# A change to a kernel

A Trainium2 kernel in raw Bass. Each change is traced through the code before it is run; then its result is given, and at the end why.

## The inputs

From the reference program:

~~~python
kernel_name = 'mk_prb_d1_jaxref_r8_7d2ec1'
~~~

The reference program's inputs, by name, type and shape:

~~~text
L0_attn_x: float32 [8, 512, 256]
L0_attn_Wq: float32 [256, 2048]
L0_attn_Wk: float32 [256, 512]
L0_attn_Wv: float32 [256, 512]
L0_attn_Wo: float32 [2048, 256]
L0_ffn_SU_ug: float32 [256]
L0_ffn_SU_dp: float32 [1024]
L0_ffn_Wscale_ug: float32 [2048]
L0_ffn_Wscale_dp: float32 [256]
L0_ffn_W_up: float32 [1024, 256]
L0_ffn_W_gate: float32 [1024, 256]
L0_ffn_W_down: float32 [256, 1024]
~~~

## The kernel

This version passes the check below. Parts that the changes do not touch are left out, as marked.

~~~python
import concourse.bass as bass
from concourse import mybir
from contextlib import ExitStack
import itertools
def attention_and_ffn_block(
    nc: bass.Bass,
    x: bass.AP,
    wq: bass.AP,
    wk: bass.AP,
    wv: bass.AP,
    wo: bass.AP,
    su_in: bass.AP,
    su_mid: bass.AP,
    scale_gate_up: bass.AP,
    scale_down: bass.AP,
    w_gate_up: bass.AP,
    w_down: bass.AP,
    cos: bass.AP,
    sin: bass.AP,
    hadamard: bass.AP,
    identity: bass.AP,
    out: bass.AP,
):
    fp32 = mybir.dt.float32
    f32r = mybir.dt.float32r
    i8 = mybir.dt.int8
    ALU = mybir.AluOpType
    ACT = mybir.ActivationFunctionType
    AX = mybir.AxisListType
    P = 128
    BATCH, T, C = x.shape
    NH, NKV, D = 32, 8, 64
    HALF = D // 2
    REP = NH // NKV
    CT = C // P
    TT = T // P
    F = w_down.shape[0]
    FT = F // P
    STEPS = NKV * TT
    EPS = 1e-5
    MASKED = -3.0e38
    KV_PER_TILE = P // HALF
    SIDES = NKV // KV_PER_TILE
    ROPE_JOBS = [("k", 0), ("q", 0), ("q", 1), ("q", 2), ("q", 3), ("q", 4), ("k", 1), ("q", 5), ("q", 6), ("q", 7)]
    JOBS = len(ROPE_JOBS)
    K_STACKED = 4 * 16
    Q_STACKED = REP * 2 * 16
    def job(kind, n):
        return ROPE_JOBS.index((kind, n))
# ... lines 50 to 64 stand in the diff
    WQ_SPLIT_SLOT = {2: 4, 8: 5, 12: 6, 16: 7}
    WO_SPLIT_SLOT = {4 * g + 5: g for g in range(2, NKV - 1)} | {31: NKV - 1}
    def rope_jobs(b, n, stage):
        return [(kind, m, b + ahead) for (kind, m, ahead), slots in ROPE_SLOTS.items()
# ... lines 69 to 76 stand in the diff
            found += [(kind, row, m, part) for kind, m, row in rope_jobs(b, n, part)]
# ... lines 78 to 90 stand in the diff
                if b and j == 1:
                    USES.append(("wo", b - 1, NKV - 1, 1))
        USES += [("v", b, 0, 0), ("v", b, 0, 1)]
        for u in range(UNITS):
            if u == UNITS - 1:
                USES += fillers(b, 2 * u)
            if u:
                USES.append(("t", b, 2 * u - 2, 0))
            if u < UNITS - 1:
                USES += fillers(b, 2 * u)
            USES += fillers(b, 2 * u + 1)
    USES.append(("wo", BATCH - 1, NKV - 1, 1))
    TURN = {what: u for u, what in enumerate(USES)}
    assert len(TURN) == len(USES)
    FILLED = list(itertools.accumulate(what[0] != "t" for what in USES))
    def place(*what):
        return TURN[what] % 2, FILLED[TURN[what]]
    def masks_upto(n):
        return n - n // TT
    MASKS = masks_upto(STEPS - 1)
    def stacked(b, g, semaphores, each):
        return semaphores[g % 2], (b * (NKV // 2) + g // 2 + 1) * each
    ctx = ExitStack()
    with ctx:
        def sb(name, shape, dt=fp32):
            return ctx.enter_context(nc.sbuf_tensor(name, shape, dt))
        def sem(name):
            return ctx.enter_context(nc.semaphore(name))
        with ExitStack() as prologue:
            wq_stage = prologue.enter_context(nc.sbuf_tensor("wq_stage", [P, 2, 2, CT, 2 * P], fp32))
            wo_stage = prologue.enter_context(nc.sbuf_tensor("wo_stage", [P, 2, 2, REP // 2, C], fp32))
            kv_stage = prologue.enter_context(nc.sbuf_tensor("kv_stage", [P, 2, CT, NKV * D], fp32))
        wq_ring = sb("wq_ring", [P, 2, 2, CT, 2 * P], f32r)
        wo_ring = sb("wo_ring", [P, 2, 2, REP // 2, C], f32r)
        wk_lo = sb("wk_lo", [P, CT, NKV * D], f32r)
        wv_lo = sb("wv_lo", [P, CT, NKV * D], f32r)
        wk_p = [sb("wk_hi", [P, CT, NKV * D], f32r), wk_lo]
        wv_p = [sb("wv_hi", [P, CT, NKV * D], f32r), wv_lo]
        wgu_p = [sb(f"wgu_{s}", [P, CT, 2 * F], f32r) for s in ("hi", "lo")]
        wd_p = [sb(f"wd_{s}", [P, FT, C], f32r) for s in ("hi", "lo")]
        wq_split_d = nc.dram_tensor("wq_split_d", [NKV, P, 2, CT, 2 * P], fp32).ap()
# ... lines 132 to 137 left out
        su_in_sb = sb("su_in_sb", [P, CT])
        su_mid_sb = sb("su_mid_sb", [P, FT])
        scale_gu_sb = sb("scale_gu_sb", [P, 2 * FT])
        x_in = sb("x_in", [P, TT, C])
        acc = sb("acc", [P, TT, C])
        stats = sb("stats", [P, TT, 6])
        moments = sb("moments", [P, TT, 2])
        spare = sb("spare", [P, 1])
        var_eps = sb("var_eps", [P, TT])
        std = sb("std", [P, TT])
        rstd = sb("rstd", [P, TT])
        xt_p = [sb(f"xt_{s}", [P, CT, T], f32r) for s in ("hi", "lo")]
        v_sb = sb("v_sb", [P, TT, NKV * D])
        prod = sb("prod", [P, 4, T])
        with ExitStack() as prologue:
            gu_stage = prologue.enter_context(nc.sbuf_tensor("gu_stage", [P, CT, 2 * F], fp32))
        v_step = sb("v_step", [P, TT - 1, NKV * D])
        staging_rest = sb("staging_rest", [P, CT * 2 * F - (TT - 1) * NKV * D])
# ... lines 156 to 166 left out
        xn = sb("xn", [P, TT, C])
# ... lines 168 to 175 left out
        S = ctx.enter_context(nc.psum_tensor("S", [P, 2, 2, 2, 2 * P], fp32))
# ... lines 177 to 201 left out
        wo_split = sem("wo_split")
# ... lines 203 to 252 left out
        o_copied = sem("o_copied")
# ... lines 254 to 264 left out
        def _(sp):
# ... lines 266 to 281 left out
            def load_wo(b, g):
# ... lines 283 to 288 left out
                if not b:
                    sp.dma_start(wo_stage[:, g % 2, 1, :, :], wo[g * 2 * P:(g + 1) * 2 * P, :].rearrange("(m p) c -> p m c", p=P)
# ... lines 291 to 315 left out
            for b in range(BATCH):
                def stack_k(n):
                    side, j = divmod(n, KV_PER_TILE)
                    wait_apart(sp, "sp", rotated, (b * JOBS + job("k", side) + 1) * 2)
                    if n >= 2:
                        wait_apart(sp, "sp", s_ready, b * STEPS + TT * (n - 1))
# ... lines 322 to 324 left out
                def stack_q(n):
                    wait_apart(sp, "sp", rotated, (b * JOBS + job("q", n) + 1) * 2)
                    if n >= 2:
                        wait_apart(sp, "sp", s_ready, b * STEPS + TT * (n - 1))
# ... lines 329 to 340 left out
                if b + 1 < BATCH:
# ... lines 342 to 348 left out
                for n in range(2, NKV):
# ... lines 350 to 353 left out
                        save_wo(0)
                        save_wo(1)
                        save_wq(4)
                    if n == (2 if b else 3):
                        load_wq(b, 6)
                    if n >= 3:
                        if not b and n >= 5:
                            save_wo(n - 3)
                        load_wo(b, n - 1)
                    if not b and n >= 3 and n <= 5:
                        save_wq(n + 2)
                    if n == 4:
                        load_wq(b, 7)
                    if 5 <= n <= 6 and b + 1 < BATCH:
                        load_wq(b + 1, n - 5)
                if not b:
                    save_wo(5)
                load_wo(b, 7)
                if b + 1 < BATCH:
                    if not b:
                        save_wo(6)
                    load_wo(b + 1, 0)
                    if not b:
                        save_wo(7)
                    load_wo(b + 1, 1)
                parts = [slice(0, 2), slice(2, 4)] if b + 1 < BATCH else [slice(0, 2), slice(2, 3), slice(3, 4)]
                for part, tiles_of_part in enumerate(parts):
                    wait_apart(sp, "sp", wo_added, (b + 1) * 2 * NKV + 2 * NKV - 1 + part)
                    sp.dma_start(out[b, :, :].rearrange("(t p) c -> p t c", p=P)[:, tiles_of_part, :],
                                 acc[:, tiles_of_part, :]).then_inc(out_stored, 16)
            sp.wait_ge(out_stored, 16 * (2 * BATCH + 2))
        @block.gpsimd
        def _(pool):
            pool.sem_inc(out_stored, 16)
            nc.gpsimd.memset(masked[:, :], MASKED).then_inc(const_done, 1)
            nc.gpsimd.memset(later_key[:, :, :], 1).then_inc(const_done, 1)
            pool.wait_ge(const_done, 2)
            nc.gpsimd.affine_select(out=later_key[:, :, :], in_=later_key[:, :, :], compare_op=ALU.is_gt,
                                    fill=0.0, base=0, pattern=[[0, REP], [1, P]],
                                    channel_multiplier=-1).then_inc(const_done, 1)
            pool.wait_ge(const_done, 3)
# ... lines 395 to 401 stand in the diff
                    pool.wait_ge(*stacked(row - 1, NKV + n - 2, q_stacked, Q_STACKED))
                if kind == "k" and (n or row):
                    prior, last = (row, KV_PER_TILE) if n else (row - 1, NKV)
                    for m in (2, 1):
                        pool.wait_ge(*stacked(prior, last - m, k_stacked, K_STACKED))
                pool.wait_ge(prod_done, row * 2 * JOBS + 2 * job(kind, n) + 2)
# ... lines 408 to 413 stand in the diff
            for level in range(3):
                src, dst = wd_stage[level % 2], wd_stage[(level + 1) % 2]
                h = 1 << level
                v_src = src.rearrange("p (a two h c) -> p a two (h c)", two=2, h=h, c=C)
                v_dst = dst.rearrange("p (a two h c) -> p a two (h c)", two=2, h=h, c=C)
                if level:
                    pool.wait_ge(butterfly, 2 * level)
                nc.gpsimd.tensor_tensor(v_dst[:, :, 0, :], v_src[:, :, 0, :], v_src[:, :, 1, :], ALU.add
                                        ).then_inc(butterfly, 1)
                nc.gpsimd.tensor_tensor(v_dst[:, :, 1, :], v_src[:, :, 0, :], v_src[:, :, 1, :], ALU.subtract
                                        ).then_inc(butterfly, 1)
                if not level:
                    rotate(0, "k", 0)
            for b in range(BATCH):
                def normalise(n):
                    wait_apart(pool, "pool", rinv_done, b * STEPS + n + 1)
                    e = e_sb[:, n % 2, :, :]
                    r = rinv[:, n % 2, :].rearrange("p (r o) -> p r o", o=1).to_broadcast([P, REP, P])
                    nc.gpsimd.tensor_tensor(e, e, r, ALU.mult).then_inc(norm_done, 1)
                def mask(n):
                    wait_apart(pool, "pool", t_copied, b * STEPS + n + 1)
                    if n >= 4:
                        pool.wait_ge(pv_done, b * STEPS + n - 3)
                    nc.gpsimd.affine_select(out=p_cur[:, n % 4, :, :], in_=pt_sb[:, n % 4, :, :], compare_op=ALU.is_ge,
                                            fill=0.0, base=0, pattern=[[0, REP], [1, P]],
                                            channel_multiplier=-1).then_inc(p_masked, 1)
                def value_step(i):
                    pool.wait_ge(v_done, b * TT + i + 1)
                    nc.gpsimd.tensor_tensor(v_step[:, i - 1, :], v_sb[:, i, :], v_sb[:, i - 1, :], ALU.subtract
                                            ).then_inc(v_stepped, 1)
                if not b:
                    rotate(b, "q", 0)
                rotate(b, "q", 1)
                pool.wait_ge(x_loaded, b * 16 + 16)
                wait_apart(pool, "pool", out_stored, 2 * b * 16 + 16)
                nc.gpsimd.tensor_copy(acc[:, :, :], x_in[:, :, :]).then_inc(acc_init, 1)
                rotate(b, "q", 2)
                for u in range(UNITS):
                    if u:
# ... lines 453 to 464 stand in the diff
                    for kind, m, row in rope_jobs(b, n, 2):
                        rotate(row, kind, m)
        @block.scalar
        def _(act):
            act.dma_start(had[:, :, :], hadamard.rearrange("s p n -> p s n")).then_inc(had_in, 16)
            act.dma_start(su_in_sb[:, :], su_in).then_inc(signs_in, 16)
            act.dma_start(su_mid_sb[:, :], su_mid).then_inc(signs_in, 16)
            act.dma_start(ident[:, :], identity).then_inc(ident_in, 16)
            act.dma_start(scale_gu_sb[:, :], scale_gate_up).then_inc(consts_in, 16)
            act.dma_start(rope_sb[:, 0, :], cos).then_inc(consts_in, 16)
            act.dma_start(rope_sb[:, 1, :], sin).then_inc(consts_in, 16)
            def deviation(row):
                act.wait_ge(var_done, row + 1)
                nc.scalar.activation(std[:, :], var_eps[:, :], ACT.Sqrt).then_inc(std_done, 1)
            def load_table(function):
                nc.scalar.activation(spare[:, :], ident[:, 0:1], function)
            def x_high(row, c):
                bank, filled = place("x", row, 0, c)
                act.wait_ge(proj_ready, filled)
                nc.scalar.activation(xt_p[0][:, c, :], PROJ[:, bank, :], ACT.Copy).then_inc(xt_hi_done, 1)
            def wq_high(m):
                act.wait_ge(wq_raw[m % 2], 16 * (m // 2 + 1))
                nc.scalar.activation(wq_ring[:, m % 2, 0, :, :], wq_stage[:, m % 2, 1, :, :], ACT.Copy, scale=D ** -0.5
                                     ).then_inc(wq_hi_done, 1)
            def wo_high(g):
                act.wait_ge(wo_raw[g % 2], 16 * (g // 2 + 1))
                nc.scalar.activation(wo_ring[:, g % 2, 0, :, :], wo_stage[:, g % 2, 1, :, :], ACT.Copy
                                     ).then_inc(wo_hi_done, 1)
            def fold_high(n):
                k, c = divmod(n, CT)
                act.wait_ge(fold_ready, n + 1)
                nc.scalar.activation(wgu_p[0][:, c, k * 512:(k + 1) * 512], S4[:, n % 4, :], ACT.Copy,
                                     scale=su_in_sb[:, c:c + 1]).then_inc(fold_hi, 1)
            deviation(0)
            act.wait_ge(ident_in, 16)
            load_table(ACT.Silu)
            act.wait_ge(wk_in, 16)
            nc.scalar.activation(wk_p[0][:, :, :], kv_stage[:, 0, :, :], ACT.Copy).then_inc(w_hi, 1)
            act.wait_ge(su_done, 2)
            fold_high(0)
            fold_high(1)
            x_high(0, 0)
            x_high(0, 1)
            wq_high(0)
            for n in range(CT, CT * 4):
# ... lines 510 to 518 left out
            for b in range(BATCH):
# ... lines 520 to 523 left out
                def silu(j):
                    bank, filled = place("gate", b, j, 0)
# ... lines 526 to 543 left out
                        src = PROJ[:, place("t", b, n, 0)[0], :].rearrange("p (r q) -> p r q", r=REP)
                    nc.scalar.activation(pt_sb[:, n % 4, :, :], src, ACT.Copy).then_inc(t_copied, 1)
                def o_copy(pair):
                    i = 2 * pair % TT
                    act.wait_ge(pv_done, b * STEPS + 2 * pair + 2)
                    for a in (1, 0):
                        nc.scalar.activation(o_half(0, i, a), O_half[a].rearrange("p s m q -> p m s q"), ACT.Copy
                                             ).then_inc(o_copied, 1)
                def h_high(j):
                    act.wait_ge(h_done, b * FT + j + 1)
                    if j >= 2:
                        act.wait_ge(down_done, b * FT + j - 1)
                    nc.scalar.activation(h_p[0][j % 2], h_sb[j % 2], ACT.Copy).then_inc(h_hi_done, 1)
                silu(0)
                if not b:
                    wq_high(1)
                h_high(0)
                silu(1)
                if not b:
                    for n in range(FT // 2):
                        wd_high(n)
                for j in range(2, FT):
                    h_high(j - 1)
                    silu(j)
                    if not b and j in (3, 5):
                        wo_high(j // 2 - 1)
                    if not b and j == 4:
                        wv_high()
                    if not b and j in WQ_SPLIT_IN_FFN:
                        wq_high(WQ_SPLIT_IN_FFN[j])
                h_high(FT - 1)
                if b + 1 < BATCH:
                    deviation(b + 1)
                load_table(ACT.Exp)
                v_copy(0)
                v_copy(1)
                def read_values(n):
                    for kind, row, m, part in fillers(b, n):
                        if kind == "v":
                            v_copy(part)
                for u in range(UNITS):
# ... lines 585 to 600 stand in the diff
                    if u < UNITS - 1:
                        exps(2 * u + 1)
                    if u == UNITS - 1 and b + 1 < BATCH:
                        load_table(ACT.Silu)
                    read_values(2 * u + 1)
                    if not b and 2 * u + 1 in WO_SPLIT_SLOT:
                        wo_high(WO_SPLIT_SLOT[2 * u + 1])
                    if u == UNITS - 1:
                        o_copy(u - 1)
        @block.vector
        def _(dve):
            def low(dst, full, high):
                return nc.vector.tensor_tensor(dst, full, high.bitcast(fp32), ALU.subtract)
            def low_scaled(dst, full, high):
                return nc.vector.scalar_tensor_tensor(out=dst, in0=full, scalar=D ** -0.5, in1=high.bitcast(fp32),
                                                      op0=ALU.mult, op1=ALU.subtract)
            dve.sem_inc(wo_added, 2 * NKV)
            def row_stats(row):
                dve.wait_ge(x_loaded, row * 16 + 16)
                for t in range(TT):
                    last = nc.vector.bn_stats(stats[:, t, :], x_in[:, t, :])
                last.then_inc(stats_done, 1)
                wait_apart(dve, "dve", stats_done, row + 1)
                for t in range(TT):
                    last = nc.vector.bn_aggr(moments[:, t, :], stats[:, t, :])
                last.then_inc(moments_done, 1)
                dve.wait_ge(moments_done, row + 1)
                nc.vector.tensor_scalar(var_eps[:, :], moments[:, :, 1], EPS, None, ALU.add).then_inc(var_done, 1)
            def row_rstd(row):
                dve.wait_ge(std_done, row + 1)
                nc.vector.reciprocal(rstd[:, :], std[:, :]).then_inc(rstd_done, 1)
            def row_normalised(row, t):
                dve.wait_ge(rstd_done, row + 1)
                nc.vector.tensor_scalar(xn[:, t, :], x_in[:, t, :], moments[:, t, 0:1], rstd[:, t:t + 1],
                                        ALU.subtract, ALU.mult).then_inc(xn_done, 1)
            def x_low(row, c):
                bank, _ = place("x", row, 0, c)
                dve.wait_ge(xt_hi_done, row * CT + c + 1)
                low(xt_p[1][:, c, :], PROJ[:, bank, :], xt_p[0][:, c, :]).then_inc(xt_done, 1)
            def products(row, kind, n, part):
                j = job(kind, n)
                bank, filled = place(kind, row, n, part)
                if part == 0 and (j or row):
                    dve.wait_ge(rotated, (row * JOBS + j) * 2)
                dve.wait_ge(proj_ready, filled)
                both = PROJ[:, bank, :].rearrange("p (a t) -> p a t", a=1).to_broadcast([P, 2, T])
                nc.vector.tensor_tensor(prod[:, 2 * part:2 * part + 2, :], both, rope_sb[:, :, :], ALU.mult
                                        ).then_inc(prod_done, 1)
            def o_low(row, pair, a):
                i = 2 * pair % TT
# ... lines 651 to 661 left out
            def wo_add(row, g, part):
                bank, filled = place("wo", row, g, part)
                k = 2 * g + part
                dve.wait_ge(proj_ready, filled)
                if k >= 2:
                    dve.wait_ge(wo_added, (row + 1) * 2 * NKV + k - 1)
                a = acc[:, 2 * part:2 * part + 2, :]
                nc.vector.tensor_tensor(a, PROJ[:, bank, :].rearrange("p (t c) -> p t c", t=2), a, ALU.add
                                        ).then_inc(wo_added, 1)
            def fold_low(n):
                k, c = divmod(n, CT)
# ... lines 673 to 680 left out
            for t in range(TT):
# ... lines 682 to 690 left out
            for c in range(CT):
                x_low(0, c)
# ... lines 693 to 696 left out
            products(0, "k", 0, 0)
            products(0, "k", 0, 1)
            fold_low(4)
            fold_low(5)
            products(0, "q", 0, 0)
            products(0, "q", 0, 1)
# ... lines 703 to 707 left out
            def wd_scale(n):
                dve.wait_ge(scale_d_in, 16)
                dve.wait_ge(fold_ready, CT * 4 + n + 1)
# ... lines 711 to 719 left out
            for b in range(BATCH):
                def hidden(j):
                    bank, filled = place("up", b, j, 0)
                    if j >= 2:
                        dve.wait_ge(h_split, b * FT + j - 1)
                    dve.wait_ge(silu_done, b * FT + j + 1)
                    dve.wait_ge(proj_ready, filled)
                    nc.vector.scalar_tensor_tensor(out=h_sb[j % 2], in0=PROJ[:, bank, :],
                                                   scalar=scale_gu_sb[:, 2 * j + 1:2 * j + 2], in1=silu_sb,
                                                   op0=ALU.mult, op1=ALU.mult).then_inc(h_done, 1)
                def h_low(j):
                    dve.wait_ge(h_hi_done, b * FT + j + 1)
                    low(h_p[1][j % 2], h_sb[j % 2], h_p[0][j % 2]).then_inc(h_split, 1)
                def fold(n):
                    wait_apart(dve, "dve", s_ready, b * STEPS + n + 1)
                    own = s_heads(n, 1)
                    if n % TT:
                        diagonal = S[:, n % 2, :, :, P // 2:P].rearrange("p b h (o k) -> p (b h) o k", o=1
                                                                         ).to_broadcast([P, REP, 2, P // 2])
                        nc.vector.copy_predicated(own.rearrange("p r (a k) -> p r a k", a=2),
                                                  diagonal_key[:, :, :].rearrange("p r (a k) -> p r a k", a=2), diagonal
                                                  ).then_inc(s_folded, 1)
                    else:
                        nothing = masked[:, :].rearrange("p (a k) -> p a k", a=1).to_broadcast([P, REP, P])
                        nc.vector.copy_predicated(own, later_key[:, :, :], nothing).then_inc(s_folded, 1)
                def fold_max(n):
                    own = s_heads(n, 1)
                    dve.wait_ge(s_folded, b * STEPS + n + 1)
                    nc.vector.tensor_reduce(negmax[:, n % 2, :], own, axis=AX.X, op=ALU.max, negate=True
                                            ).then_inc(max_done, 1)
                def inverse_sum(n):
                    dve.wait_ge(exp_done, b * STEPS + n + 1)
                    nc.vector.reciprocal(rinv[:, n % 2, :], rowsum[:, n % 2, :]).then_inc(rinv_done, 1)
                for j in HIDDEN_AFTER[0]:
                    if j:
                        h_low(j - 1)
                    hidden(j)
                    if b and not j:
                        o_low(b - 1, STEPS // 2 - 1, 1)
                        o_low(b - 1, STEPS // 2 - 1, 0)
                    elif b:
                        wo_add(b - 1, NKV - 1, 1)
                if not b:
                    wq_low(1)
                    for n in range(FT // 2):
                        wd_scale(n)
# ... lines 766 to 772 stand in the diff
                        products(b, "q", n, 1)
                    else:
                        h_low(j - 1)
                    hidden(j)
                    if not b:
                        if j in (2, 3, 5):
                            wd_low(j // 2 + j % 2)
                        if j == 4:
                            wv_low()
                        if j in (5, 6):
                            wo_low(j - 5)
                        if j in WQ_SPLIT_IN_FFN:
                            wq_low(WQ_SPLIT_IN_FFN[j])
                h_low(FT - 1)
                if b + 1 < BATCH:
                    row_stats(b + 1)
                dve.wait_ge(down_done, (b + 1) * FT)
                dve.wait_ge(acc_init, b + 1)
                nc.vector.tensor_tensor(acc[:, :, :], S4[:, :, 0:C], acc[:, :, :], ALU.add).then_inc(ffn_added, 1)
                dve.wait_ge(ffn_added, b + 1)
# ... lines 793 to 811 stand in the diff
                    for n in (2 * u, 2 * u + 1):
                        if not b and n in WQ_SPLIT_SLOT:
                            wq_low(WQ_SPLIT_SLOT[n])
                    if u < UNITS - 1:
                        inverse_sum(2 * u)
                    for n in (2 * u, 2 * u + 1):
                        if n == 1 and b + 1 < BATCH:
                            row_rstd(b + 1)
                        if n in NORMALISED_SLOTS and b + 1 < BATCH:
                            row_normalised(b + 1, NORMALISED_SLOTS.index(n))
                        if b == BATCH - 1 and n == 2 * UNITS - 1:
                            o_low(b, u - 1, 1)
                            o_low(b, u - 1, 0)
                        for kind, row, m, part in fillers(b, n):
                            if kind == "wo":
                                wo_add(row, m, part)
                            elif kind in ("q", "k"):
                                products(row, kind, m, part)
                    if not b and 2 * u + 1 in WO_SPLIT_SLOT:
                        wo_low(WO_SPLIT_SLOT[2 * u + 1])
            for t in range(2):
                bank, filled = place("wo", BATCH - 1, NKV - 1, 1)
                dve.wait_ge(proj_ready, filled + t)
                if not t:
                    dve.wait_ge(wo_added, (BATCH + 1) * 2 * NKV - 2)
                nc.vector.tensor_tensor(acc[:, 2 + t, :], PROJ[:, (bank + t) % 2, 0:C], acc[:, 2 + t, :], ALU.add
                                        ).then_inc(wo_added, 1)
        @block.tensor
        def _(pe):
            def three(dst, lhs, rhs, first=True, last=True):
                nc.tensor.matmul(dst, lhs[0], rhs[0], start=first, stop=False)
                nc.tensor.matmul(dst, lhs[0], rhs[1], start=False, stop=False)
                return nc.tensor.matmul(dst, lhs[1], rhs[0], start=False, stop=last)
            def has_read(u):
                what, row, n, part = USES[u]
                if what == "wo":
                    return wo_added, (row + 1) * 2 * NKV + 2 * n + part + 1
                if what == "x":
                    return xt_done, row * CT + part + 1
                if what == "t":
                    return t_copied, row * STEPS + n + 1
                if what == "v":
                    return v_done, row * TT + part + 1
                if what == "gate":
                    return silu_done, row * FT + n + 1
                if what == "up":
                    return h_done, row * FT + n + 1
                return prod_done, row * 2 * JOBS + 2 * job(what, n) + part + 1
            def bank(*what):
                u = TURN[what]
                if u >= 2:
                    pe.wait_ge(*has_read(u - 2))
                return PROJ[:, u % 2, :]
            def transposed_x(row, c):
                dst = bank("x", row, 0, c)
                for t in range(TT):
                    pe.wait_ge(xn_done, row * TT + t + 1)
                    last = nc.tensor.transpose(dst[:, t * P:(t + 1) * P], xn[:, t, c * P:(c + 1) * P], ident[:, :])
                last.then_inc(proj_ready, 1)
            def project(row, kind, n, part):
                dst = bank(kind, row, n, part)
                pe.wait_ge(xt_done, row * CT + CT)
                if kind == "q":
# ... lines 875 to 882 left out
                for c in range(CT):
                    last = three(dst, [a[:, c, col:col + P] for a in w], [a[:, c, :] for a in xt_p],
                                 c == 0, c == CT - 1)
                last.then_inc(proj_ready, 1)
            def project_out(row, g, part, apart=False):
                dst = bank("wo", row, g, part)
                pe.wait_ge(o_split, (row * STEPS + TT * g) // 2 + part + 1)
# ... lines 890 to 893 left out
                for t in range(2):
                    to = dst[:, t * C:(t + 1) * C]
                    if apart and t:
                        last.then_inc(proj_ready, 1)
                        u = TURN["wo", row, g, part]
# ... lines 899 to 905 left out
            def fold_gate_up(k):
                pe.wait_ge(gu_in[k], 16)
                for c in range(CT):
                    n = k * CT + c
                    if n >= 4:
                        pe.wait_ge(fold_lo, n - 3)
                    for cc in range(CT):
                        last = nc.tensor.matmul(S4[:, n % 4, :], had[:, c * cc, :], gu_stage[:, cc, k * 512:(k + 1) * 512],
                                                start=cc == 0, stop=cc == CT - 1)
# ... lines 915 to 922 left out
            for c in range(CT):
# ... lines 924 to 932 left out
            def down_weights():
                pe.wait_ge(butterfly, 6)
                pe.wait_ge(fold_lo, CT * 4)
# ... lines 936 to 938 left out
            for b in range(BATCH):
                def values(i):
# ... lines 941 to 943 left out
                    for c in range(CT):
                        last = three(dst, [a[:, c, i * P:(i + 1) * P] for a in xt_p], [a[:, c, :] for a in wv_p],
                                     c == 0, c == CT - 1)
                    last.then_inc(proj_ready, 1)
                def hidden(name, j):
                    col = (2 * j + (name == "up")) * P
                    dst = bank(name, b, j, 0)
                    if not b:
                        pe.wait_ge(fold_lo, CT * (j // 2 + 1))
                    for c in range(CT):
                        last = three(dst, [a[:, c, col:col + P] for a in wgu_p], [a[:, c, :] for a in xt_p],
                                     c == 0, c == CT - 1)
                    last.then_inc(proj_ready, 1)
                def down(j, tokens=range(TT)):
# ... lines 958 to 963 left out
                    if TT - 1 in tokens:
                        last.then_inc(down_done, 1)
                def scores(n):
                    g, i = divmod(n, TT)
# ... lines 968 to 1002 left out
                    return slice(a * HP, (a + 1) * HP)
                def values_own(row, pair):
                    pe.wait_ge(t_copied, row * STEPS + 2 * pair + 2)
                    pe.wait_ge(v_done, row * TT + min(2 * pair + 2, TT))
                    if pair:
                        pe.wait_ge(o_split, row * STEPS // 2 + pair)
                    for s in range(2):
                        g, i = divmod(2 * pair + s, TT)
                        heads = slice(g * D, (g + 1) * D)
                        for odd in range(2):
                            for a in range(2):
                                nc.tensor.matmul(O_half[a][odd * D:(odd + 1) * D, s, :, :], v_sb[side(a), max(i - 1, 0), heads],
                                                 pt_sb[side(a), (2 * pair + s) % 4, odd:REP:2, side(a)],
                                                 start=s == 0, stop=False)
                    pe.wait_ge(v_stepped, row * (TT - 1) + min(2 * pair + 1, TT - 1))
                    for s in range(2):
                        g, i = divmod(2 * pair + s, TT)
                        heads = slice(g * D, (g + 1) * D)
                        if i:
                            pe.wait_ge(p_masked, row * MASKS + masks_upto(2 * pair + s))
                            for odd in range(2):
                                for a in range(2):
                                    last = nc.tensor.matmul(O_half[a][odd * D:(odd + 1) * D, s, :, :],
                                                            v_step[side(a), i - 1, heads], p_cur[side(a), (2 * pair + s) % 4, odd:REP:2, side(a)],
                                                            start=False, stop=False)
                    last.then_inc(pv_begun, 1)
                def values_other(row, pair):
                    pe.wait_ge(pv_begun, row * STEPS // 2 + pair + 1)
                    for s in range(2):
                        g, i = divmod(2 * pair + s, TT)
                        heads = slice(g * D, (g + 1) * D)
                        for odd in range(2):
                            for a in range(2):
                                if a or i:
                                    last = nc.tensor.matmul(O_half[a][odd * D:(odd + 1) * D, s, :, :],
                                                            v_sb[side(1 - a), i - (not a), heads],
                                                            pt_sb[side(1 - a), (2 * pair + s) % 4, odd:REP:2, side(a)],
                                                            start=False, stop=s == 1)
                    last.then_inc(pv_done, 2)
                for n in range(4):
                    for j in HIDDEN_AFTER[n]:
                        alternate = n in (1, 2) and j == HIDDEN_AFTER[n][0]
# ... lines 1045 to 1051 stand in the diff
                                values_own(b - 1, STEPS // 2 - 1)
                                values_other(b - 1, STEPS // 2 - 1)
                        if b and j == 1:
                            project_out(b - 1, NKV - 1, 1)
                        if j >= 2:
                            down(j - 2, range(TT // 2, TT) if alternate and b else range(TT))
                    if not b and not n:
                        down_weights()
                down(FT - 2)
                values(0)
                down(FT - 1)
                values(1)
                pe.wait_ge(ffn_added, b + 1)
                def fill(n):
                    for kind, row, m, part in fillers(b, n):
                        if kind == "wo":
                            project_out(row, m, part)
                        elif kind == "x":
                            transposed_x(row, part)
                        elif kind == "v":
                            values(part)
                        else:
                            project(row, kind, m, part)
                for u in range(UNITS):
                    if u < UNITS - 1:
                        scores(2 * u)
                        if u >= 2:
                            values_other(b, u - 2)
                        scores(2 * u + 1)
                        if u:
                            transposes(2 * u - 2)
                            transposes(2 * u - 1)
                        fill(2 * u)
                        fill(2 * u + 1)
                    else:
                        values_other(b, u - 2)
                        fill(2 * u)
                        transposes(2 * u - 2)
                        transposes(2 * u - 1)
                        if b == BATCH - 1:
                            values_own(b, u - 1)
# ... lines 1093 to 1096 left out
            project_out(BATCH - 1, NKV - 1, 1, apart=True)
def kernel(**inputs):
# ... lines 1099 to 1102 left out
    NH, NKV, D, T = 32, 8, 64, 512
    C = a["L0_attn_x"].shape[2]
# ... lines 1105 to 1120 left out
    named = {
        "x": a["L0_attn_x"], "wq": wq, "wk": wk, "wv": a["L0_attn_Wv"], "wo": a["L0_attn_Wo"],
# ... lines 1123 to 1129 left out
    for name, v in named.items():
        v = np.ascontiguousarray(v)
        arrays[name] = v
        args.append(nc.dram_tensor(name, v.shape, mybir.dt.from_np(v.dtype), kind="ExternalInput").ap())
    shape = a["L0_attn_x"].shape
    args.append(nc.dram_tensor("out", shape, mybir.dt.float32, kind="ExternalOutput").ap())
# ... lines 1136 to 1138 left out
~~~

## The check

Each version is built for the chip and then run in the instruction-level simulator with its race detector on. The run must end, and the outputs must be finite and agree with the reference within bounds. A version can fail by a data race, a semaphore race, a deadlock, NaN or inf, wrong values, a read of memory that it has not written, or a refusal by the build. The simulator fills memory that was never written with NaN and refuses most reads of bytes that still belong to an earlier tile.

## Change 1, to the kernel above

~~~diff
--- before.py
+++ after.py
@@ -50,15 +50,12 @@
     NEXT = 1
     UNITS = STEPS // 2 + 1
     ROPE_SLOTS = {("q", 3, 0): (0, 2, 2), ("q", 4, 0): (4, 5, 6), ("k", 1, 0): (8, 9, 9), ("q", 5, 0): (10, 12, 12),
-                  ("q", 6, 0): (14, 16, 16), ("q", 7, 0): (18, 20, 20), ("k", 0, NEXT): (25, 26, 26),
-                  ("q", 0, NEXT): (28, 30, 30)}
-    X_SLOTS = (23, 24)
+                  ("q", 6, 0): (14, 16, 16), ("q", 7, 0): (18, 19, 19), ("k", 0, NEXT): (24, 25, 25),
+                  ("q", 0, NEXT): (28, 29, 29), ("q", 1, NEXT): (32, None, None)}
+    X_SLOTS = (21, 23)
     NORMALISED_SLOTS = (10, 12, 14, 16)
-    WO_SLOTS = {TT * g + TT + 3 + 2 * part: (g, part) for g in range(1, NKV - 1) for part in range(2)}
-    WO_SLOTS[22] = WO_SLOTS.pop(23)
-    WO_SLOTS[24] = WO_SLOTS.pop(25)
-    WO_SLOTS[32] = WO_SLOTS.pop(33)
-    WO_SLOTS |= {6: (0, 0), 7: (0, 1), 33: (NKV - 1, 0)}
+    WO_SLOTS = {6: (0, 0), 7: (0, 1), 11: (1, 0), 13: (1, 1), 15: (2, 0), 17: (2, 1), 20: (3, 0), 21: (3, 1), 22: (4, 0), 23: (4, 1),
+                26: (5, 0), 27: (5, 1), 30: (6, 0), 31: (6, 1), 33: (NKV - 1, 0)}
     LAST_WO_SLOTS = {n: what for n, what in WO_SLOTS.items() if n < 22}
     LAST_WO_SLOTS |= {23: (4, 0), 25: (4, 1), 27: (5, 0), 29: (5, 1), 31: (6, 0), 32: (6, 1), 33: (NKV - 1, 0)}
     WQ_SPLIT_IN_FFN = {2: 2, 6: 3}
@@ -69,8 +66,6 @@
                 if slots[stage] == n and b + ahead < BATCH]
     def fillers(b, n):
         found = []
-        if n in X_SLOTS and b + 1 < BATCH:
-            found.append(("x", b + 1, 0, X_SLOTS.index(n)))
         if n in (1, 3):
             found.append(("v", b, 0, 2 + n // 2))
         for part in range(2):
@@ -78,13 +73,17 @@
         wo_slots = WO_SLOTS if b + 1 < BATCH else LAST_WO_SLOTS
         if n in wo_slots:
             found.append(("wo", b, *wo_slots[n]))
+        if n in X_SLOTS and b + 1 < BATCH:
+            found.append(("x", b + 1, 0, X_SLOTS.index(n)))
         return found
     HIDDEN_AFTER = {0: [0, 1], 1: [2, 3], 2: [4, 5], 3: [6, 7]}
     USES = [("x", 0, 0, 0), ("x", 0, 0, 1), ("k", 0, 0, 0), ("k", 0, 0, 1), ("q", 0, 0, 0), ("q", 0, 0, 1)]
     for b in range(BATCH):
         for n in range(4):
             for j in HIDDEN_AFTER[n]:
-                if n in (1, 2) and j == HIDDEN_AFTER[n][0]:
+                if b and j == 2:
+                    USES += [("gate", b, j, 0), ("q", b, n, 1), ("up", b, j, 0)]
+                elif n in (1, 2) and j == HIDDEN_AFTER[n][0]:
                     USES += [("q", b, n, 0), ("gate", b, j, 0), ("q", b, n, 1), ("up", b, j, 0)]
                 else:
                     USES += [("gate", b, j, 0), ("up", b, j, 0)]
@@ -395,7 +394,7 @@
             nc.gpsimd.tensor_copy(diagonal_key[:, :, :], later_key[:, :, :]).then_inc(const_done, 1)
             pool.wait_ge(const_done, 4)
             nc.gpsimd.memset(diagonal_key[0:P // 2, :, P // 2:P], 0).then_inc(const_done, 1)
-            def rotate(row, kind, n):
+            def rotate(row, kind, n, between=None):
                 if kind == "q" and n >= 2:
                     pool.wait_ge(*stacked(row, n - 2, q_stacked, Q_STACKED))
                 elif kind == "q" and row:
@@ -408,6 +407,8 @@
                 y = qy[:, n % 2, :, :] if kind == "q" else ky[:, :, :]
                 nc.gpsimd.tensor_tensor(y[:, 0, :], prod[:, 0, :], prod[:, 3, :], ALU.subtract
                                         ).then_inc(rotated, 1)
+                if between:
+                    between()
                 nc.gpsimd.tensor_tensor(y[:, 1, :], prod[:, 2, :], prod[:, 1, :], ALU.add
                                         ).then_inc(rotated, 1)
             pool.wait_ge(wd_in, 16)
@@ -453,12 +454,17 @@
                         normalise(2 * u - 1)
                     if u < TT - 1:
                         value_step(u + 1)
-                    for n in (2 * u - 2, 2 * u - 1):
-                        for kind, m, row in rope_jobs(b, n, 2):
-                            rotate(row, kind, m)
-                    for n in (2 * u - 2, 2 * u - 1):
-                        if n >= 0 and n % TT:
-                            mask(n)
+                    def masks():
+                        for n in (2 * u - 2, 2 * u - 1):
+                            if n >= 0 and n % TT:
+                                mask(n)
+                    if u == 2:
+                        rotate(b, "q", 3, masks)
+                    else:
+                        for n in (2 * u - 2, 2 * u - 1):
+                            for kind, m, row in rope_jobs(b, n, 2):
+                                rotate(row, kind, m)
+                        masks()
                     if u < UNITS - 1:
                         normalise(2 * u)
                 for n in (2 * UNITS - 2, 2 * UNITS - 1):
@@ -585,16 +591,14 @@
                     for n in (2 * u, 2 * u + 1):
                         if not b and n in WQ_SPLIT_SLOT:
                             wq_high(WQ_SPLIT_SLOT[n])
-                    next_input = 2 * u == X_SLOTS[1] and b + 1 < BATCH
-                    if next_input:
-                        x_high(b + 1, 0)
+                    for c in range(CT):
+                        if u == X_SLOTS[c] // 2 + 1 and b + 1 < BATCH:
+                            x_high(b + 1, c)
                     if u >= 2:
                         o_copy(u - 2)
                     if u:
                         t_copy(2 * u - 2)
                         t_copy(2 * u - 1)
-                    if next_input:
-                        x_high(b + 1, 1)
                     if u < UNITS - 1:
                         exps(2 * u)
                     read_values(2 * u)
@@ -766,7 +770,8 @@
                 for j in range(2, FT):
                     n = j // 2
                     if j in (2, 4):
-                        products(b, "q", n, 0)
+                        if not b or n > 1:
+                            products(b, "q", n, 0)
                         if not b and j == 2:
                             wd_low(0)
                         h_low(j - 1)
@@ -793,19 +798,17 @@
                 for u in range(UNITS):
                     if u:
                         inverse_sum(2 * u - 1)
-                    next_input = 2 * u == X_SLOTS[1] and b + 1 < BATCH
-                    if next_input:
-                        x_low(b + 1, 0)
                     if u < UNITS - 1:
                         fold(2 * u)
                     if u >= 2:
                         o_low(b, u - 2, 1)
+                    for c in range(CT):
+                        if u == X_SLOTS[c] // 2 + 1 and b + 1 < BATCH:
+                            x_low(b + 1, c)
                     if u < UNITS - 1:
                         fold_max(2 * u)
                     if u >= 2:
                         o_low(b, u - 2, 0)
-                    if next_input:
-                        x_low(b + 1, 1)
                     if u < UNITS - 1:
                         fold(2 * u + 1)
                         fold_max(2 * u + 1)
@@ -1045,7 +1048,7 @@
                         for part, name in enumerate(("gate", "up")):
                             if alternate and part and b:
                                 down(j - 2, range(TT // 2))
-                            if alternate:
+                            if alternate and (part or not b or n > 1):
                                 project(b, "q", n, part)
                             hidden(name, j)
                             if b and not j and name == "gate":
~~~

### Trace

1. The diff, hunk by hunk.
 - Slots: ROPE_SLOTS moves q7, next k0 and next q0, and adds `("q", 1, NEXT): (32, None, None)`. X_SLOTS becomes (21, 23). WO_SLOTS becomes a literal.
 - `fillers`: the x entry is appended after wo instead of first.
 - USES: for `b and j == 2` the q part 0 use is dropped.
 - Pool: `rotate` gains `between`; unit 2 runs the masks between the two halves of rotating q3.
 - Scalar and vector: `x_high` and `x_low` for c run at u == X_SLOTS[c] // 2 + 1, that is units 11 and 12.
 - Vector and tensor: for b ≥ 1 the FFN skips q1 part 0.

2. Constants: STEPS = 8·4 = 32, UNITS = 17, n runs 0..33, CT = 2 (C = 256 from the shape of the input, [8, 512, 256]), FT = 8 from HIDDEN_AFTER. The USES loop is `if u == UNITS-1: fillers(2u); if u: t(2u-2); if u<UNITS-1: fillers(2u); fillers(2u+1)`. It lists one "t" per unit, although two transposes are made per unit; the helper for odd n is in lines left out. The scalar branch `src = PROJ[:, place("t", b, n, 0)[0]...]` serves one n parity only, so odd n uses another PSUM place.

3. Uniqueness and completeness of USES. Is q1 of row 1 listed once per part? In row 0, filler 32 runs the rope stage 0, giving ("q",1,1,0). In row 1, j == 2 adds ("q", b, n, 1) with n = 1, giving ("q",1,1,1). For n = 2, j = 4 both q2 parts stay. `None == n` is never true, so stages 1 and 2 add nothing. For the last row `b + ahead < BATCH` drops the job. If BATCH is 2, `if b` is row 1 only, and rows beyond behave alike. WO for a non-last row: 15 entries (0..6 twice, 7 part 0) plus the (7,1) use after j == 1. LAST_WO_SLOTS takes keys below 22: 6, 7, 11, 13, 15, 17, 20, 21, which are groups 0..3, then (4,0) onward. It is complete.

4. Do the wo entries stay in order and after their producers? `project_out` waits `o_split` ≥ (row·32 + 4g)//2 + part + 1, so g=1 part 0 needs 3 and part 1 needs 4 (row 0). `o_low(b, u-2, ...)` in unit u gives pair u-2, with count presumably u-1 after unit u. Pair 2g+part is therefore split in unit 2g+part+2, slots 4g+2part+4 and up.
 - (0,0) at 6: pair 0, unit 2. Fine.
 - (0,1) at 7: pair 1, unit 3; slot 7 is unit 3.
 - (1,0) at 11: pair 2, unit 4. (1,1) at 13: pair 3, unit 5.
 - (2,0) at 15: pair 4, unit 6. (2,1) at 17: pair 5, unit 7.
 - (3,0) at 20: pair 6, unit 8. (3,1) at 21: pair 7, unit 9.
 - (4,0) at 22: pair 8, unit 10. (4,1) at 23: pair 9, unit 11.
 - (5,0) at 26: pair 10, unit 12. (5,1) at 27: pair 11, unit 13.
 - (6,0) at 30: pair 12, unit 14. (6,1) at 31: pair 13, unit 15.
 - (7,0) at 33: pair 14, unit 16.
 Each is at or before its own unit. In the same unit the vector queue does o_low early, before its filler reads, so no cycle forms there; the old table had the same lag at best.

5. wo weight ring: `wo_high(4g+5 → g)` splits group g ≥ 2 in row 0 at slots 13, 17, 21, 25, 29 and 31 (g = 7). Each use comes later: g=2 at 15 (split 13), g=3 at 20 (17), g=4 at 22 (21), g=5 at 26 (25), g=6 at 30 (29), g=7 at 33 (31). Does splitting into a ring half wait for the previous reader? Group g replaces g-2; group 4 at 21 replaces group 2, last used at 17; group 5 at 25 replaces 3, last at 21; group 6 at 29 replaces 4, last at 23; group 7 at 31 replaces 5, last at 27. `wo_high` itself waits only on `wo_raw`. On the vector engine `wo_add(2,1)` is done in unit 8, and `wo_high(4)` is at the end of scalar unit 10. Is there an ordering from PE's reads to the scalar write? Scalar unit 10 earlier ran `t_copy(18)`, which follows PE's transposes(18), issued after fill(17) and completing in program order. So PE's read of group 2 is done. For group 5: t_copy in unit 12 waits PE transposes(22) in unit 12, after fill(21) of unit 10. Group 6 in unit 14 follows group 4 in unit 11. Group 7 at unit 15 follows group 5 in unit 13: PE transposes(28) of unit 15 come after. Vector's wo_low follows its own wo_add and the later unit's s_ready. Closed, as far as race.

6. Loads for the wo ring in later rows are in the SP queue at `load_wo`, lines left out; they wait on some count of project_out, and counts are by g, not slot.

7. x slots. PE order in unit 10: scores(20), values_other, scores(21), transposes 18, 19, fill(20), fill(21). Fillers at 21: wo (3,1), then x c0. At 23: wo (4,1), then x c1. `x_high` c0 at u == 21//2+1 = 11, c1 at u == 23//2+1 = 12. Scalar unit 11: x_high(0) first, needing PE unit 10 fill. Vector unit 11: inverse_sum(21), fold(22), o_low(9,1), x_low(0), fold_max(22).

8. Does the PROJ bank rotation deadlock? Uses after x0: unit 11 "t"(20), then fillers(22): wo(4,0), then fillers(23): wo(4,1), x1. "t"(20) is TURN x0+1, its `has_read(u-2)` is wo(3,1), done by vector in unit 10 fillers. wo(4,0) is x0+2 and waits `xt_done` for c0: vector unit 11, which needs x_high(0) and fold(22), the latter needing scores(22), already issued at PE unit 11 start. o_low(9,1) needs o_copy(9), scalar unit 11, which comes after x_high(0) and needs `pv_done` for pair 9 from values_other(b, 9), issued by PE in unit 11 before transposes. All before fill(22). wo(4,1) waits t_copied ≥ 21: scalar t_copy(20) in unit 11, after o_copy. Fine. x1 waits wo(4,0) added: vector fillers of unit 11, after fold(23), fold_max(23) and inverse_sum(22), which needs exps(22), scalar after t_copy(21). Fine.

9. Unit 12: "t"(22) waits wo(4,1), vector unit 11. Next filler at 24: k0 part 0 of the next row, which follows x1 by two, waits x_low(1), vector unit 12, likewise reachable: x_high(1) starts scalar unit 12, fold(24) from scores(24), o_low(10,1). `project` also waits xt_done ≥ (row+1)·CT; x_low(1) in vector unit 12 is before it. Good. Slot 25: k part 1; waits k part... t(22) then k0.0 — turn of k0.1 minus 2 is t(22)? Sequence: x1, t22, k0.0, k0.1: yes, t_copied, scalar unit 12. Fine. xn is ready: NORMALISED_SLOTS end at 16, before slot 21.

10. Overwriting xt: does x of row b+1 destroy xt still read by row b? Row b's last readers are q7 projections. ROPE_SLOTS q7 is (18, 19, 19): PE fill(18) and fill(19) in unit 9. x_high(0) waits `proj_ready` of x0 transposes in unit 10, after fill(19); PE completes in program order and the increment marks the fill of x0, so earlier matmuls are done. hidden and values are earlier. xt_p[1] is written by vector after xt_hi_done. Closed.

11. Product and rotate order. `products` for part 0 waits rotated ≥ (row·10+j)·2. Rope stage 2 of q7 at 19: pool rotates it in unit 10 (n = 18, 19), and k0 NEXT at 25 in unit 13, q0 NEXT at 29 in unit 15. Slot 28's q0.0 on vector waits k0 rotated; pool unit 13 does it after normalise(25); vector slot 28 is unit 14. Pool k rotate waits k_stacked of (row-1, 8-1, 8-2): stack_k of groups 7 and 6 of row 0, on SP. q0 rotate waits q_stacked of `row-1, NKV+n-2` = q6 of row 0.

12. New: ("q",1,NEXT) part 0 at slot 32. Vector unit 16: `products(1,"q",1,0)` waits rotated ≥ (10+2)·2 = 24, where job q1 is index 2. The pool's q0 rotate at unit 15 gives that count, since pool unit 15 covers n = 28, 29. It needs prod_done for q0.1, vector slot 29 in unit 14. No cycle. Pool's rotate(1,"q",1) is in row 1 before unit loop, with prod_done ≥ 20+4+2; part 1 product comes in row 1 FFN. Does prod get overwritten between? Next products after q1.0 is q1.1. Order of prod_done: q1.0 then q1.1. Counts hold.

13. Weights for q1 of row 1 at slot 32: `load_wq(b + 1, n - 5)` at n = 5, 6 loads wq 0 and 1 for row 1 from SP. For n = 6 it sits after stack waits s_ready ≥ 4·5 = 20 and save/load waits of lines left out. SP issue point for n = 6 also waits rotated of q6, and load_wo(b,5), which needs project_out(3) read, slot 21. All before slot 32. wq(1) replaces wq slot of q7 (index 1), last read at 19. n = 6 load: the waiting is reachable. No cycle with slot 32.

14. PE unit 16: values_other(b,14), fill(32), transposes(30), (31), then the rest left out. USES at u = 16: fillers(32) then t(30), then fillers(33): wo(7,0). Fillers(32) before: was wo(6,1) at 32; now q1.0 in a non-last row. Bank for q1.0: two before is wo(6,0)? Unit 15: t(28), fillers 30: wo(6,0), 31: wo(6,1); so q1.0 waits wo(6,0), t(30) waits wo(6,1), wo(7,0) waits q1.0 `prod_done`. Vector unit 16 reaches filler 32 after o_low(14): needs o_copy(14), from values_other(b,14), issued. Scalar unit 16: o_copy(14) then t_copies; fine. Vector: n = 32 products, n = 33 wo_add. Then gate(1,0) waits t(30).. order: q1.0, t30, wo7.0, gate, up. Fine. T_copies in unit 16 wait transposes after fill(32), no dependence back.

15. Row 1 FFN. USES j = 2: gate, q1.1, up. PE: `for part, name`: part 0: project skipped since `part or not b or n > 1` is false; hidden gate. part 1: `down(...)` if b, project part 1, hidden up. Order gate, q.1, up matches. Vector: products q1.0 skipped, h_low(1), then `products(b,"q",n,1)` (in the lines before `else`), hidden(2). The first hunk's line order for q.1 lies between `h_low(j - 1)` and hidden, as before. Bank check: gate2 waits two uses back; preceding uses: gate1, up1, wo(7,1) (j == 1). So gate(2) waits up1's h_done; vector does hidden(1) earlier. q1.1 waits wo(7,1) added, vector after hidden(1). up2 waits gate2's silu_done: scalar. Fine.

16. Pool unit 2 for `b`: original list rope_jobs n = 2, 3 stage 2: q3 at 2 in (0,2,2), row b, so `rotate(b,"q",3,masks)` is the same job; `rotate` waits are the same. masks at unit 2: n = 2, 3, both with n % 4 nonzero; mask waits t_copied ≥ 3 and 4, scalar unit 2. Could q3's second half be needed for that? Vector progress needs it: products q4 part 0 at slot 4 in unit 2 waits rotated for q3, and part 1 at slot 5 follows it; vector stalls there, after inverse_sum(4). Masks need t_copy(2), (3), from PE transposes in unit 2, before fill(4). No cycle. The half-1 y tile is written before masks, and prod is held since products of q4.0 wait for both increments. SP `rotated` waits use full counts.

17. Does vector stall on q4.0 in unit 2 block scalar t_copy(3)? PE transposes(2) wait normalise from pool unit 1/2: normalise(3) at unit 2 start, before rotate, needing inverse_sum(3), vector at unit 2 start. Fine.

18. fold_max with wait additions: `x_low` between s_folded writes and reads changes none of the counts. PROJ bank access by x_low (vector) and x_high (scalar) is ordered by xt_hi_done, and the other bank is distinct in PSUM; the Trainium skill has collisions per bank × quadrant, and one [P, 512] fp32 use is one whole bank.

19. wq splits of row 0: WQ_SPLIT_SLOT 16 → 7, read at 18; 12 → 6, read at 14. save_wo for g 5, 6, 7 wait splits; SP `load_wo(b+1, 1)` waits reads of group 7 part 1, in row order; slot 31 split stands before. `load_wo(b+1,0)` replaces group 6, read by slot 31; nothing in slot 32 depends on it.

20. Forecast: every count meets its new slot. The riskiest new access is the early overwrite of xt at unit 11; PE program order with `proj_ready` of x0 after the q7 projections at 18 and 19 closes it. The waits in unseen helpers leave some doubt, chiefly the SP load of wq 1 for row 1 and odd transposes.

Verdict before the run: it passes the check (chance of passing: 80 in 100).

### Result

The version failed with a data race.

~~~text
RaceCondition: Single-core race (core 0)
READ(o_hi) without proper synchronization with prior op WRITE(o_hi) which is Activation instruction #175, but this READ is only synchronized with Activation instructions through #174.
Prior Instruction I-4037 : ACT Activation out=[dt.float32r@o_hi_set:[[1024, 128], [512, 2], [128, 2], [1, 64]]] in=[dt.float32@O_set:[[512, 128], [64, 2], [128, 2], [1, 64]], 0, 1, 0] func=ActivationFunctionType.Copy  update:S[o_copied]++1
Current Instruction I-11704 :  PE Matmult wait:S[wo_split]>=4 out=[dt.float32@PROJ_set:[[1024, 128], [1, 256]]] in=[dt.float32r@wo_ring_set+1024:[[2048, 128], [1, 256]], dt.float32r@o_hi_set:[[1024, 128], [1, 128]]] start_tensor_calc=True stop_tensor_calc=False tile_size=(128, 128) tile_position=(0, 0) 
~~~

## Trying a fix

`PE Matmult` waits `wo_split` >= 4 and reads `wo_ring_set+1024` and the start of `o_hi`: `project_out` of group 3, part 0, hence pair 6. Activation #175, likely the `a` = 0 half of `o_copy(8)`, writes those columns, since `i = 2 * pair % TT` is 0 for pairs 6 and 8. `o_copy(8)` runs in unit 10, once `values_other(b, 8)` has raised `pv_done`; the tensor engine issues that before `fill(20)`. `20: (3, 0)` in `WO_SLOTS` therefore reads pair 6 after its successor may land. Step 4 checked only the earliest slot. Pair p must be read by slot 2p + 7, here 19. All other entries, `LAST_WO_SLOTS` included, meet that. A repair needs the read ahead of `values_other(b, 8)`; an added wait at slot 20 could not restore pair 6.

~~~diff
--- before.py
+++ after.py
@@ -55,5 +55,5 @@
     X_SLOTS = (21, 23)
     NORMALISED_SLOTS = (10, 12, 14, 16)
-    WO_SLOTS = {6: (0, 0), 7: (0, 1), 11: (1, 0), 13: (1, 1), 15: (2, 0), 17: (2, 1), 20: (3, 0), 21: (3, 1), 22: (4, 0), 23: (4, 1),
+    WO_SLOTS = {6: (0, 0), 7: (0, 1), 11: (1, 0), 13: (1, 1), 15: (2, 0), 17: (2, 1), 19: (3, 0), 21: (3, 1), 22: (4, 0), 23: (4, 1),
                 26: (5, 0), 27: (5, 1), 30: (6, 0), 31: (6, 1), 33: (NKV - 1, 0)}
     LAST_WO_SLOTS = {n: what for n, what in WO_SLOTS.items() if n < 22}
~~~

Slot 19 puts the read in unit 9, before `values_other(b, 8)`, so `pv_done` orders `o_copy(8)` after it. Pair 6 and the split of group 3 come from unit 8. The new order is q7 part 0, q7 part 1, wo (3, 0), t(18); its bank waits are met by vector products and `wo_add` in unit 9, without a cycle. `LAST_WO_SLOTS` inherits the move. The left-out SP waits and a second hidden fault remain the risk. Chance of passing: 86 in 100.

The patched version passed the check.

The pass bears out the window rule for (3, 0) in the simulator; the patched version was not run on a chip. The patch cures the fault by queue order and adds no wait. The try's sentence that a repair needs the read ahead of `values_other(b, 8)` is too strict: it holds for a repair by slot order alone. It gives up one slot: (3, 0) returns to 19, where it stood before the change, and the rest of the change stays. The printed tables show no other entry past its window. Which copy was instruction #175 stays an inference.

## Why change 1 failed

The deciding rule comes from the code: away from the end of a row, a part of pair p may be read only in slots 2p+4 to 2p+7. `o_copy` is held back only by `pv_done` among the printed waits, so the queue order of the tensor engine alone protects the half. The old formula gave 19, the last safe slot.

The Trainium skill's architecture page calls engines independent without a semaphore, so a chip could project the later pair's data.

The trace in hindsight. Step 4 went wrong. It proved only the lower edge, `slots 4g+2part+4 and up`, then accepted "(3,0) at 20: pair 6, unit 8" with a remark that the old table had the same lag at best. That remark is false for (3, 0), which the old table had at 19. So is "Each is at or before its own unit": slot 20 is unit 10, two units after unit 8. No upper edge was sought.

All other entries of the new table fit their windows, several at the last slot (11, 13, 15, 17, 21), so the table had no slack there. The patched version puts (3, 0) at its last slot too.

Step 5 asked the reuse question for `wo_ring` but never for `o_hi`. Step 20's "every count meets its new slot" therefore misses the fault, since no count holds the overwrite until the read is done. Its verdict of passing was false, and its riskiest access, `xt`, was not the faulty one.

To carry over. When a schedule table moves a consumer later, compute both ends of its slot: when its data is ready, and when the next producer of the same buffer half is released. If the only thing that holds that producer back is a semaphore raised by a compute instruction on the consumer's own queue, a compute read must be issued ahead of that instruction for that semaphore to cover it; otherwise something else, such as a wait for the read on the producer's engine, has to protect it.
